# A change to a kernel

A Trainium2 kernel in raw Bass. Each change is traced through the code before it is run; then its result is given, and at the end why.

## The inputs

From the reference program:

~~~python
kernel_name = 'mk_adaln_d1_jaxref_r8_0d9c51'
~~~

The reference program's inputs, by name, type and shape:

~~~text
L0_attn_x: float32 [2, 1024, 256]
L0_attn_Wq: float32 [256, 256]
L0_attn_bq: float32 [256]
L0_attn_Wk: float32 [256, 256]
L0_attn_bk: float32 [256]
L0_attn_Wv: float32 [256, 256]
L0_attn_bv: float32 [256]
L0_attn_Wo: float32 [256, 256]
L0_attn_bo: float32 [256]
L0_ffn_gate_w: float32 [32, 256]
L0_ffn_w1: float32 [32, 256, 176]
L0_ffn_w2: float32 [32, 176, 256]
L0_ffn_w3: float32 [32, 256, 176]
L0_ffn_sw1: float32 [256, 352]
L0_ffn_sw2: float32 [352, 256]
L0_ffn_sw3: float32 [256, 352]
L0_c: float32 [2, 256]
L0_wmod: float32 [256, 1536]
~~~

## The kernel

This version passes the check below. Parts that the changes do not touch are left out, as marked.

~~~python
from contextlib import ExitStack
import numpy as np
import concourse.bass as bass
from concourse import mybir
F32 = mybir.dt.float32
BF16 = mybir.dt.bfloat16
U32 = mybir.dt.uint32
ALU = mybir.AluOpType
ACT = mybir.ActivationFunctionType
AX = mybir.AxisListType
P = 128
B, S, D = 2, 1024, 256
T = B * S
NT = T // P
BLK = 512
NB = T // BLK
TPB = BLK // P
H, HD = 16, 16
HG = 4
NG = H // HG
DC = D // P
E, TOPK, CAP, INTER = 32, 6, 256, 176
IB = INTER - P
SI = 2 * INTER
SM = [(0, 128), (128, 128), (256, SI - 256)]
NMOD = 6
NEG = -1.0e30
EPS = 1e-5
MIN_GATE = 0.25
Q_SCALE = float(HD) ** -0.5
VW = HD + 1
NPARTS = 3
ROW_OF_KPART = (0, 3, 5)
NPROD = 6
ROW_ALIBI = NPROD * HD
ROW_NMAX = ROW_ALIBI + 3
K_MAX = ROW_NMAX
K_EXP = ROW_NMAX + 2
SLOTS = E * CAP
SPT = SLOTS // P
SPE = CAP // P
RING = 4
COL_B = 2 * P
W13 = COL_B + 64 + IB
STACKS, VRING = 3, 3
NBANKS = 7
UNITS = [(b, qb, g) for b in range(B) for qb in range(S // BLK) for g in range(NG)]
NU = len(UNITS)
MAX_TILES = 4
EXP_TILES = 3
JOB_TILES = 4
class Clocks:
    def __init__(self):
        self.free = dict.fromkeys(("PE", "ACT", "DVE", "POOL", "SP"), 0.0)
        self.at = {}
        self.parts = []
        self.ring = {}
        self.banks, self.user, self.bank_of = [0.0] * NBANKS, [None] * NBANKS, {}
# ... lines 59 to 84 left out
    def width(it):
        u = it[1]
        if it[0] == "max":
            return (it[2] + 1) * P if it[4] == UNITS[u][1] else BLK
        return BLK - max(0, it[2] - TPB * UNITS[u][1]) * P
# ... lines 90 to 109 left out
    RINGS = {"max": "M", "qk": "S"}
    DEPTH = {"M": MAX_TILES, "S": EXP_TILES, "job": JOB_TILES}
# ... lines 112 to 146 left out
def plan():
    def maxes(u):
        return [("max", u, qt, hl, half) for qt in range(TPB) for hl in range(HG) for half in range(UNITS[u][1] + 1)] + [("neg", u), ("nmax", u)]
    def exps(u):
        n, out = TPB * (UNITS[u][1] + 1), []
        for kt in range(n + 1):
            if kt < n:
                out += [("qk", u, kt, hl) for hl in range(HG)]
            if kt:
                out.append(("pv", u, kt - 1))
        return out + [("acc", u)]
    def normed(tb):
        return [("ln", tb, pr) for pr in range(2)] + [("resid", tb)]
    def project(tb):
        return [("qkp", tb, s, c) for c in range(DC) for s in range(2)] + [("vp", tb, pr) for pr in range(2)]
    def close_x(tb):
        return [("ctxT", tb, 0), ("ctxT", tb, 1), ("wo", tb, 0), ("wo", tb, 1), ("ln2s", tb), ("ln2", tb)]
    def close_h(tb):
        return [("h2T", tb, 0), ("h2T", tb, 1), ("gate", tb)]
    def close_r(tb):
        return [("route", tb, n) for n in range(5)] + [("rank", tb), ("pos", tb)]
    def shared(tb):
        return [(k, tb, m) for m in range(len(SM)) for k in ("sg", "sm")] + [("sd", tb, pr) for pr in range(2)]
    clocks, items = Clocks(), []
    def straight(part):
        for it in part:
            if it[0] != "mod":
                clocks.run(it, True)
                continue
            for k, name in enumerate(("cT", "gwT", "modT")):
                clocks.bank_of[name], clocks.user[k], clocks.banks[k] = (k, None), name, clocks.free["DVE"]
        items.extend(part)
# ... lines 179 to 217 left out
    while any(streams[:3]):
# ... lines 219 to 236 left out
        placed.add(it)
    last = NB - 1
    straight([("ctx", NU - 1), ("free",)])
    chain = close_x(last) + close_h(last) + close_r(last)
    others = streams[3] + [x for tb in range(EARLY_SHARED, NB) for x in shared(tb)]
    while chain or others:
        s = chain if chain and (not others or clocks.run(chain[0], False) < CHAIN_FIRST) else others
        if s is others and others[0][1] == last and ("h2T", last, 1) in chain:
            s = chain
        if s is others and others[0] == ("sd", last, 0) and ("tab",) not in items:
            items.append(("tab",))
        it = s.pop(0)
# ... lines 249 to 251 left out
EXTRA_GAP = 0.8
CHAIN_FIRST = 1.5
FILL_COST = 1.0
PA = 0.03
DA = 0.15
AA = 0.08
AL = 0.4
BALANCE = 0
EARLY_SHARED = 1
def load_expert(sp, e, w1, w3, w2, w13_slot, w2_slot, loaded):
    w13 = w13_slot[:, 0:DC * W13].rearrange("p (c n) -> p c n", c=DC)
    for w, k in ((w1, 0), (w3, 1)):
        src = w[bass.ds(e, 1)].rearrange("e (c p) i -> p (e c) i", p=P)
        sp.dma_start(w13[:, :, P * k:P * (k + 1)], src[:, :, 0:P]).then_inc(loaded, 16)
        sp.dma_start(w13[:, :, COL_B + 64 * k:COL_B + 64 * k + IB], src[:, :, P:INTER]).then_inc(loaded, 16)
    sp.dma_start(w2_slot[:, 0, :], w2[bass.ds(e, 1), 0:P, :].rearrange("e p d -> (e p) d")).then_inc(loaded, 16)
    sp.dma_start(w2_slot[0:IB, 1, :], w2[bass.ds(e, 1), P:INTER, :].rearrange("e p d -> (e p) d")).then_inc(loaded, 16)
LOADS_PER_EXPERT = 6
def adaln_kernel(nc, x, Wq, bq, Wk, bk, Wv, bv, Wo, bo, gate_w, w1, w2, w3, sw1, sw2, sw3, c_in, wmod,
                 alibi, ones_rows, zero_row, masks, ident_in, tri_in, iota_in, tok_in, slot_init, out):
    ITEMS, BANK_OF = plan()
# ... lines 273 to 276 left out
    VAR = {it: n for n, it in enumerate(i for i in ITEMS if i[0] in ("stat", "ln2s"))}
    READER = {"ln": "A", "qkp": "A", "vp": "D", "nmax": "A", "ctx": "D", "ctxT": "A", "wo": "D",
# ... lines 279 to 285 left out
    JOB = {n: j for j, (n, _) in enumerate(jobs)}
    seen, READ = {"A": 0, "D": 0}, []
# ... lines 288 to 290 left out
    def upto(kind, accepts):
        return max(ORD[it] + 1 for it in ITEMS if it[0] == kind and accepts(it))
    def stack_loads(u):
        return NPARTS * (2 + UNITS[u][1]) + 1
    def key_block(u, kt):
        return 2 * UNITS[u][0] + kt // TPB
    def diagonal(u, kt):
        j = kt - TPB * UNITS[u][1]
        return (j * P, True) if j >= 0 else (0, False)
    ctx = ExitStack()
    with ctx:
        def sb(name, shape, dt=F32):
            return ctx.enter_context(nc.sbuf_tensor(name, shape, dt))
        def sem(name):
            return ctx.enter_context(nc.semaphore(name))
        q_parts, k_parts = ([nc.dram_tensor(f"{n}_parts{i}", [NPARTS, NG * HD, HG, BLK], BF16, kind="Internal").ap()
                             for i in range(NB)] for n in "qk")
        h2_rows = nc.dram_tensor("h2_rows", [T + CAP, D], F32, kind="Internal").ap()
        slot_table = nc.dram_tensor("slot_table", [SLOTS, 2], F32, kind="Internal").ap()
        bank = [ctx.enter_context(nc.psum_tensor(f"bank{i}", [P, 512], F32)) for i in range(8)]
# ... lines 311 to 346 left out
        before = sb("before", [P, NT + 1, E], BF16)
# ... lines 348 to 350 left out
        tab = sb("tab", [P, SPT, 2])
        tab_ix = sb("tab_ix", [P, SPT], U32)
        tab_w = sb("tab_w", [P, B, SPT])
        with ExitStack() as early:
            wm = early.enter_context(nc.sbuf_tensor("wm", [P, DC, NMOD * D], F32))
            c_rep = early.enter_context(nc.sbuf_tensor("c_rep", [P, DC * B, P], F32))
# ... lines 357 to 361 left out
        with ExitStack() as first:
            def sb1(name, shape, dt=F32):
                return first.enter_context(nc.sbuf_tensor(name, shape, dt))
# ... lines 365 to 381 left out
        w2_sb = [sb(f"w2_sb{i}", [P, 2, D]) for i in range(RING)]
        idx_st = [sb(f"idx_st{i}", [P, SPE], U32) for i in range(RING)]
        idx_add = [sb(f"idx_add{i}", [P, SPE], U32) for i in range(2)]
        wt_st = [sb(f"wt_st{i}", [P, B, SPE]) for i in range(RING)]
        gate_0 = [sb(f"gate_0{i}", [P, SPE, D]) for i in range(2)]
        gate_w_sb = [sb(f"gate_w_sb{i}", [P, SPE, D]) for i in range(2)]
        xg = [sb(f"xg{i}", [P, SPE, D]) for i in range(RING)]
        xgT = [sb(f"xgT{i}", [P, DC, CAP]) for i in range(2)]
        sigA, hidA = ([sb(f"{n}{i}", [P, CAP]) for i in range(2)] for n in ("sigA", "hidA"))
        sigB, hidB = ([sb(f"{n}{i}", [IB, CAP]) for i in range(2)] for n in ("sigB", "hidB"))
        ob = [sb(f"ob{i}", [P, SPE, D]) for i in range(2)]
        l_x = [sem(f"l_x{i}") for i in range(NB)]
        l_first, l_rest, l_c, l_wm, l_wm_rest, l_wqk, l_wvo, l_ones, l_init, l_sw, l_h2, l_scat, l_tab = (
# ... lines 395 to 397 left out
        e_w, e_x = ([sem(f"{n}{i}") for i in range(RING)] for n in ("e_w", "e_x"))
        e_added, pool_at, add_ix = sem("e_added"), sem("pool_at"), sem("add_ix")
        dve_chain, act_chain, pool_chain = sem("dve_chain"), sem("act_chain"), sem("pool_chain")
        job_full = sem("job_full")
        job_read = {"A": sem("job_read_act"), "D": sem("job_read_dve")}
        (set_up, c_exped, c_acted, wo_scaled, var_set, rstd_set, xhat_set, resid_set, parts_set,
         max_full, max_read, nm_set, score_full, exp_done, pv_done, ctxf_set, x2hat_set, h2_set, nlmax_set, sexp_set,
         member_set, slots_set, route_step, ranks_set, sig_set, y_set, tabix_set, pads_set) = (sem(n) for n in (
             "set_up", "c_exped", "c_acted", "wo_scaled", "var_set", "rstd_set", "xhat_set", "resid_set", "parts_set", "max_full", "max_read", "nm_set", "score_full", "exp_done", "pv_done", "ctxf_set",
             "x2hat_set", "h2_set", "nlmax_set", "sexp_set", "member_set", "slots_set", "route_step", "ranks_set", "sig_set", "y_set", "tabix_set", "pads_set"))
        e_staged, e_turned, e_xT, e_up, e_sig, e_hid, e_down, e_ob, e_gate0, e_gate = (sem(n) for n in (
            "e_staged", "e_turned", "e_xT", "e_up", "e_sig", "e_hid", "e_down", "e_ob", "e_gate0", "e_gate"))
        N_FIRST, N_REST = 5, 7
        block = ctx.enter_context(nc.Block())
        def wait_read(eng, name):
            r, n = READ[JOB[name]]
            eng.wait_ge(job_read[r], n)
        def wait_full(eng, name):
            eng.wait_ge(job_full, JOB[name] + 1)
        @block.sync
        def _(sp):
# ... lines 419 to 508 left out
            with sp.Fori(1, E // RING) as i:
                for r in range(RING):
                    sp.wait_ge(e_down, (i - 1) * RING + r + 1)
                    load_expert(sp, i * RING + r, w1, w3, w2, w13_sb[r], w2_sb[r], e_w[r])
            sp.wait_ge(e_added, 16 * SPE * E)
        @block.tensor
        def _(pe):
            def begin(name):
                k, before = BANK_OF[name]
                if before is not None and before[0] == "max":
                    pe.wait_ge(max_read, ORD[before] + 1)
                elif before is not None and before[0] == "qk":
                    pe.wait_ge(exp_done, ORD[before] + 1)
                elif before is not None:
                    wait_read(pe, before)
                return bank[k]
# ... lines 525 to 527 left out
            for it in ITEMS:
# ... lines 529 to 616 left out
                elif kind == "pv":
# ... lines 618 to 625 left out
                    if kt == TPB:
                        wait_read(pe, ("vp", kb, 1))
                    last = kt == TPB * (UNITS[u][1] + 1) - 1
                    for hl in range(HG):
                        ins = pe.matmul(pv_bank[32 * hl:32 * hl + VW, q0:BLK],
                                        v_aug[kb % VRING][:, kt % TPB, HG * UNITS[u][2] + hl, :],
                                        p_t[:, m % 2, hl, q0:BLK], start=(kt == 0), stop=last)
                    ins.then_inc(pv_done, 1)
                elif kind == "ctx":
# ... lines 635 to 715 left out
            def turn(i, r):
                e = i * RING + r
                pe.wait_ge(e_x[r], 32 * i + 32)
                if not (isinstance(e, int) and e < 2):
                    pe.wait_ge(e_xT, e - 1)
                for c in range(DC):
                    for s in range(SPE):
                        ins = pe.transpose(bank[6 + r % 2][:, (SPE * c + s) * P:(SPE * c + s + 1) * P],
                                           xg[r][:, s, c * P:(c + 1) * P], ident[:, :])
                ins.then_inc(e_turned, 1)
            def up(i, r):
                e = i * RING + r
                pe.wait_ge(e_w[r], 16 * LOADS_PER_EXPERT * i + 16 * LOADS_PER_EXPERT)
                pe.wait_ge(e_xT, e + 1)
                if not (isinstance(e, int) and e < 2):
                    pe.wait_ge(e_hid, e - 1)
                a_bank, c_bank = bank[2 * (r % 2)], bank[2 * (r % 2) + 1]
# ... lines 733 to 741 left out
            def down(i, r):
                e = i * RING + r
                pe.wait_ge(e_hid, e + 1)
                if not (isinstance(e, int) and e < 2):
                    pe.wait_ge(e_ob, e - 1)
                for s in range(SPE):
                    o = bank[4 + r % 2][:, D * s:D * (s + 1)]
                    pe.matmul(o, hidA[r % 2][:, s * P:(s + 1) * P], w2_sb[r][:, 0, :], start=True, stop=False)
                    ins = pe.matmul(o, hidB[r % 2][:, s * P:(s + 1) * P], w2_sb[r][0:IB, 1, :], start=False, stop=True)
                ins.then_inc(e_down, 1)
            turn(0, 0)
            def body(i, first=False, last=False):
                for r in range(RING):
                    if not (last and r == RING - 1):
                        turn(i + (r + 1) // RING, (r + 1) % RING)
                    up(i, r)
                    if not (first and r == 0):
                        down(i if r else i - 1, (r - 1) % RING)
            body(0, first=True)
            with pe.Fori(1, E // RING - 1) as i:
                body(i)
            body(E // RING - 1, last=True)
            down(E // RING - 1, RING - 1)
        @block.scalar
        def _(act):
# ... lines 767 to 836 left out
            def sigs(i, r):
                e = i * RING + r
                act.wait_ge(e_up, e + 1)
                if not (isinstance(e, int) and e < 2):
                    act.wait_ge(e_hid, e - 1)
                act.activation(sigA[r % 2][:, :], bank[2 * (r % 2)][:, 0:CAP], ACT.Silu)
                act.activation(sigB[r % 2][:, :], bank[2 * (r % 2) + 1][0:IB, 0:CAP], ACT.Silu).then_inc(e_sig, 1)
            def gates(i, r):
                e = i * RING + r
                act.wait_ge(e_staged, e + 1)
                if not (isinstance(e, int) and e < 2):
                    act.wait_ge(e_gate, e - 1)
                for s in range(SPE):
                    ins = act.activation(gate_0[r % 2][:, s, :], gb[:, 0, :], ACT.Copy, scale=wt_st[r][:, 0, s:s + 1])
                ins.then_inc(e_gate0, 1)
            def body(i):
                for r in range(RING):
                    gates(i, r)
                    sigs(i, r)
# ... lines 856 to 859 left out
        def _(dve):
            chain = [0]
            def link(ins):
                chain[0] += 1
                ins.then_inc(dve_chain, 1)
                dve.wait_ge(dve_chain, chain[0])
            def split(it):
                n = ORD[it]
                wait_read(dve, it)
                v, pt = v32[:, n % 2, :], parts[:, n % 2, :, :]
                if n:
                    dve.wait_ge(parts_set, n)
                link(dve.tensor_tensor(res[:, :], v, pt[:, 0, :], ALU.subtract))
                link(dve.tensor_copy(pt[:, 1, :], res[:, :]))
                dve.tensor_tensor(pt[:, 2, :], res[:, :], pt[:, 1, :], ALU.subtract).then_inc(parts_set, 1)
            def gate_of(dst, src):
                link(dve.tensor_scalar(sign2[:, :], src, 0.0, 2.0, ALU.is_ge, ALU.mult))
                link(dve.tensor_scalar(sign[:, :], sign2[:, :], -1.0, None, ALU.add))
                link(dve.tensor_tensor(mag[:, :], src, sign[:, :], ALU.mult))
                return dve.scalar_tensor_tensor(out=dst, in0=mag[:, :], scalar=MIN_GATE, in1=sign[:, :],
                                                op0=ALU.max, op1=ALU.mult)
            def row_stats(tiles, into, n):
                if n:
                    dve.wait_ge(var_set, n)
                for i in range(TPB):
                    ins = dve.bn_stats(stats[:, i, :], x_sb[:, tiles + i, :])
                link(ins)
                for i in range(TPB):
                    ins = dve.bn_aggr(into[:, tiles + i, :], stats[:, i, :])
                ins.then_inc(var_set, 1)
# ... lines 890 to 893 left out
            for it in ITEMS:
# ... lines 895 to 913 left out
                elif kind == "row":
                    _, b, k = it
                    wait_full(dve, it)
                    jb = bank[BANK_OF[it][0]]
                    if k == 0:
                        dve.tensor_copy(sb_row[:, b, :], jb[:, D:2 * D])
                        gate_of(ga[:, b, :], jb[:, 0:D]).then_inc(job_read["D"], 1)
                    else:
                        dve.tensor_scalar(cb1[:, b, :], jb[:, 0:D], 1.0, None, ALU.add)
                        gate_of(gb[:, b, :], jb[:, D:2 * D]).then_inc(job_read["D"], 1)
                elif kind == "ln":
                    _, tb, pr = it
                    n = ORD[it]
                    dve.wait_ge(rstd_set, VAR[("stat", tb)] + 1)
                    if n >= 2:
                        wait_full(dve, ("ln", tb - 1, pr))
                    for i in range(2):
                        t = TPB * tb + 2 * pr + i
                        ins = dve.tensor_scalar(xhat[:, n % 2, i, :], x_sb[:, t, :], mv[:, t, 0:1], rstd[:, t:t + 1],
                                                ALU.subtract, ALU.mult)
                    ins.then_inc(xhat_set, 1)
                elif kind == "qkp":
                    split(it)
                elif kind == "vp":
                    _, tb, pr = it
                    wait_full(dve, it)
                    if pr == 0:
                        if tb == 0:
                            dve.wait_ge(set_up, 1)
                            dve.wait_ge(l_rest, 16 * N_REST)
                        if tb >= VRING:
                            dve.wait_ge(pv_done, upto("pv", lambda i: key_block(i[1], i[2]) == tb - VRING))
                    for i in range(2):
                        ins = dve.tensor_tensor(v_aug[tb % VRING][:, 2 * pr + i, :, 0:HD],
                                                bank[BANK_OF[it][0]][:, D * i:D * (i + 1)].rearrange("p (h d) -> p h d", h=H),
                                                bv_row[:, :].rearrange("p (h d) -> p h d", h=H), ALU.add)
                    ins.then_inc(job_read["D"], 1)
                elif kind == "max":
                    _, u, qt, hl, half = it
                    w = (qt + 1) * P if half == UNITS[u][1] else BLK
                    dve.wait_ge(max_full, ORD[it] + 1)
                    dve.reduce_max(rmax[:, half, qt, hl:hl + 1], bank[BANK_OF[it][0]][:, 0:w], AX.X).then_inc(max_read, 1)
                elif kind == "neg":
                    u = it[1]
                    dve.wait_ge(max_read, upto("max", lambda i: i[1] == u))
                    if u:
                        wait_full(dve, ("nmax", u - 1))
                    m = rmax[:, 0]
                    if UNITS[u][1]:
                        m = rmax1[:, :, :]
                        link(dve.tensor_tensor(m, rmax[:, 0], rmax[:, 1], ALU.max))
                    link(dve.tensor_scalar(nm[:, :, 0, :], m, -1.0, None, ALU.mult))
                    dve.scalar_tensor_tensor(out=nm[:, :, 1, :], in0=m, scalar=-1.0, in1=nm[:, :, 0, :],
                                             op0=ALU.mult, op1=ALU.subtract).then_inc(nm_set, 1)
                elif kind == "acc":
                    u = it[1]
                    dve.wait_ge(pv_done, upto("pv", lambda i: i[1] == u))
                    if u:
                        wait_full(dve, ("ctx", u - 1))
                    dve.tensor_copy(ctx_f[:, :], pv_bank[:, :]).then_inc(ctxf_set, 1)
                elif kind == "ctx":
                    u = it[1]
                    g = UNITS[u][2]
                    wait_full(dve, it)
                    if g == 0 and u:
                        wait_full(dve, ("ctxT", u // NG - 1, 1))
                    jb = bank[BANK_OF[it][0]][:, :].rearrange("p (t h d) -> p t h d", t=TPB, h=HG)
                    link(dve.reciprocal(ctx_r[:, :, :, :], jb[:, :, :, HD:HD + 1]))
                    dve.tensor_tensor(ctx_tok[:, :, HG * HD * g:HG * HD * (g + 1)].rearrange("p t (h d) -> p t h d", h=HG),
                                      jb[:, :, :, 0:HD], ctx_r[:, :, :, :].to_broadcast([P, TPB, HG, HD]),
                                      ALU.mult).then_inc(job_read["D"], 1)
                elif kind == "wo":
                    _, tb, pr = it
                    wait_full(dve, it)
                    dve.wait_ge(resid_set, tb + 1)
                    xs = x_sb[:, TPB * tb + 2 * pr:TPB * tb + 2 * pr + 2, :]
                    dve.tensor_tensor(xs, bank[BANK_OF[it][0]][:, :].rearrange("p (t d) -> p t d", t=2), xs,
                                      ALU.add).then_inc(job_read["D"], 1)
                elif kind == "ln2s":
                    wait_read(dve, ("wo", it[1], 1))
                    row_stats(TPB * it[1], mv2, VAR[it])
                elif kind == "ln2":
                    tb = it[1]
                    dve.wait_ge(rstd_set, VAR[("ln2s", tb)] + 1)
                    if tb:
                        dve.wait_ge(l_h2, 16 * tb)
                        wait_full(dve, ("h2T", tb - 1, 1))
                    for i in range(TPB):
                        t = TPB * tb + i
                        ins = dve.tensor_scalar(h2[:, i, :], x_sb[:, t, :], mv2[:, t, 0:1], rstd2[:, t:t + 1],
                                                ALU.subtract, ALU.mult)
                    ins.then_inc(x2hat_set, 1)
                    if tb == NB - 1:
                        h2b = lambda v: v[:, tb // 2:tb // 2 + 1, :].to_broadcast([P, TPB, D])
                        dve.wait_ge(x2hat_set, tb + 1)
                        link(dve.tensor_tensor(h2[:, :, :], h2[:, :, :], h2b(cb1), ALU.mult))
                        dve.tensor_tensor(h2[:, :, :], h2[:, :, :], h2b(sb_row), ALU.add).then_inc(h2_set, 1)
                elif kind == "gate":
                    wait_full(dve, it)
                    jb = bank[BANK_OF[it][0]][:, 0:TPB * E].rearrange("p (t e) -> p t e", t=TPB)
                    dve.tensor_copy(lg[:, :, :], jb).then_inc(job_read["D"], 1)
                    wait_read(dve, it)
                    dve.tensor_reduce(nlmax[:, :], lg[:, :, :], AX.X, ALU.max, negate=True).then_inc(nlmax_set, 1)
                elif kind == "route":
                    _, tb, n = it
                    if n:
                        dve.wait_ge(route_step, 5 * tb + n)
                    if n == 0:
                        dve.wait_ge(sexp_set, tb + 1)
                        if tb:
                            dve.wait_ge(slots_set, tb)
                        link(dve.reciprocal(rsum[:, :], esum[:, :]))
                        for i in range(TPB):
                            ins = dve.tensor_scalar(score[:, i, :], sc_exp[:, i, :], rsum[:, i:i + 1], None, ALU.mult)
                    elif n == 1:
                        for i in range(TPB):
                            ins = dve.max(top[:, i, :], score[:, i, :])
                    elif n == 2:
                        for i in range(TPB):
                            ins = dve.max_index(topi[:, i, :], top[:, i, :], score[:, i, :])
                    elif n == 3:
                        dve_copy = dve.tensor_copy(topf[:, :, :], topi[:, :, :])
                        link(dve_copy)
                        for i in range(TPB):
                            ins = dve.tensor_tensor(onehot[:, i, :, :],
                                                    iota_e[:, :].rearrange("p (a e) -> p a e", a=1).to_broadcast([P, TOPK, E]),
                                                    topf[:, i, 0:TOPK].rearrange("p (k a) -> p k a", a=1)
                                                    .to_broadcast([P, TOPK, E]), ALU.is_equal)
                    else:
                        if tb:
                            wait_full(dve, ("pos", tb - 1))
                        with nc.allow_low_precision(reason="counts up to one are exact"):
                            ins = dve.tensor_reduce(member[:, :, :], onehot[:, :, :, :].rearrange("p t k e -> p t e k"),
                                                    AX.X, ALU.add)
                    ins.then_inc(route_step, 1)
                elif kind == "pos":
                    tb = it[1]
                    wait_full(dve, it)
                    jb = bank[BANK_OF[it][0]]
                    for i in range(TPB):
                        ins = dve.tensor_tensor(onepos[:, i, :, :], onehot[:, i, :, :],
                                                jb[:, E * i:E * (i + 1)].rearrange("p (a e) -> p a e", a=1)
                                                .to_broadcast([P, TOPK, E]), ALU.mult)
                    ins.then_inc(job_read["D"], 1)
                    wait_read(dve, it)
                    dve.tensor_reduce(posk[:, :, :], onepos[:, :, :, :], AX.X, ALU.add).then_inc(ranks_set, 1)
                elif kind == "sg":
                    _, tb, m = it
                    n, rn = ORD[it], SM[m][1]
                    dve.wait_ge(sig_set, n + 1)
                    dve.scalar_tensor_tensor(out=s_act[0:rn, n % 2, :], in0=s_act[0:rn, n % 2, :], scalar=1.0,
                                             in1=bank[BANK_OF[it][0]][0:rn, :], op0=ALU.add, op1=ALU.mult)\
                       .then_inc(job_read["D"], 1)
                elif kind == "sm":
                    _, tb, m = it
                    n, rn = ORD[it], SM[m][1]
                    wait_full(dve, it)
                    wait_read(dve, ("sg", tb, m))
                    if m == 0 and tb:
                        wait_full(dve, ("sd", tb - 1, 1))
                    dve.tensor_tensor(s_hid[0:rn, m, :], s_act[0:rn, n % 2, :], bank[BANK_OF[it][0]][0:rn, :],
                                      ALU.mult).then_inc(job_read["D"], 1)
                elif kind == "tab":
                    dve.wait_ge(l_tab, 16)
                    link(dve.tensor_scalar(tab_w[:, 1, :], tab[:, :, 0], float(S), None, ALU.is_ge))
                    link(dve.tensor_tensor(tab_w[:, 1, :], tab_w[:, 1, :], tab[:, :, 1], ALU.mult))
                    dve.tensor_tensor(tab_w[:, 0, :], tab[:, :, 1], tab_w[:, 1, :], ALU.subtract)
                    dve.tensor_copy(tab_ix[:, :], tab[:, :, 0]).then_inc(tabix_set, 1)
                elif kind == "sd":
                    _, tb, pr = it
                    n = ORD[it]
                    wait_full(dve, it)
                    if n >= 2:
                        dve.wait_ge(l_y[n % 2], 16 * (n // 2))
                    wait_read(dve, ("wo", tb, 1))
                    if n:
                        dve.wait_ge(y_set, n)
                    for i in range(2):
                        ins = dve.scalar_tensor_tensor(out=y_init[:, n % 2, i, :], in0=bank[BANK_OF[it][0]][:, D * i:D * (i + 1)],
                                                       scalar=0.5, in1=gb[:, tb // 2, :], op0=ALU.mult, op1=ALU.mult)
                    ins.then_inc(job_read["D"], 1)
                    wait_read(dve, it)
                    t = TPB * tb + 2 * pr
                    dve.tensor_tensor(y_init[:, n % 2, :, :], y_init[:, n % 2, :, :], x_sb[:, t:t + 2, :],
                                      ALU.add).then_inc(y_set, 1)
            def keep_xT(i, r):
                e = i * RING + r
                dve.wait_ge(e_turned, e + 1)
                if not (isinstance(e, int) and e < 2):
                    dve.wait_ge(e_up, e - 1)
                dve.tensor_copy(xgT[r % 2][:, :, :], bank[6 + r % 2][:, :].rearrange("p (c t) -> p c t", c=DC))\
                   .then_inc(e_xT, 1)
            def hids(i, r):
                e = i * RING + r
                dve.wait_ge(e_sig, e + 1)
                if not (isinstance(e, int) and e < 2):
                    dve.wait_ge(e_down, e - 1)
                dve.tensor_tensor(hidA[r % 2][:, :], sigA[r % 2][:, :], bank[2 * (r % 2)][:, CAP:2 * CAP], ALU.mult)
                dve.tensor_tensor(hidB[r % 2][:, :], sigB[r % 2][:, :], bank[2 * (r % 2) + 1][64:64 + IB, 0:CAP],
                                  ALU.mult).then_inc(e_hid, 1)
            def gates(i, r):
                e = i * RING + r
                dve.wait_ge(e_gate0, e + 1)
                if not (isinstance(e, int) and e < 2):
                    dve.wait_ge(e_ob, e - 1)
                for s in range(SPE):
                    ins = dve.scalar_tensor_tensor(out=gate_w_sb[r % 2][:, s, :], in0=gb[:, 1, :], scalar=wt_st[r][:, 1, s:s + 1],
                                                   in1=gate_0[r % 2][:, s, :], op0=ALU.mult, op1=ALU.add)
                ins.then_inc(e_gate, 1)
            def weigh(i, r):
                e = i * RING + r
                dve.wait_ge(e_down, e + 1)
                dve.wait_ge(e_gate, e + 1)
                if not (isinstance(e, int) and e < 2):
                    dve.wait_ge(e_added, 16 * SPE * (e - 1))
                dve.tensor_tensor(ob[r % 2][:, :, :], bank[4 + r % 2][:, :].rearrange("p (s d) -> p s d", s=SPE),
                                  gate_w_sb[r % 2][:, :, :], ALU.mult).then_inc(e_ob, 1)
            keep_xT(0, 0)
            def body(i, first=False, last=False):
                for r in range(RING):
                    if not (last and r == RING - 1):
                        keep_xT(i + (r + 1) // RING, (r + 1) % RING)
                    gates(i, r)
                    hids(i, r)
                    if not (first and r == 0):
                        weigh(i if r else i - 1, (r - 1) % RING)
            body(0, first=True)
            with dve.Fori(1, E // RING - 1) as i:
                body(i)
            body(E // RING - 1, last=True)
            weigh(E // RING - 1, RING - 1)
        @block.gpsimd
        def _(pool):
            chain = [0]
            def link(ins):
                chain[0] += 1
                ins.then_inc(pool_chain, 1)
                pool.wait_ge(pool_chain, chain[0])
            link(pool.memset(neg_half[:, :], -0.5))
            pool.memset(before[:, 0, :], 0.0)
            for v in v_aug:
                pool.memset(v[:, :, :, HD:VW], 1.0)
            pool.memset(zero_b[:, :], 0.0).then_inc(set_up, 1)
            for it in ITEMS:
                kind = it[0]
                if kind in ("stat", "ln2s"):
                    into, mvx = (rstd, mv) if kind == "stat" else (rstd2, mv2)
                    t = slice(TPB * it[1], TPB * (it[1] + 1))
                    pool.wait_ge(var_set, VAR[it] + 1)
                    link(pool.tensor_scalar(var_e[:, t], mvx[:, t, 1], 1.0, EPS, ALU.mult, ALU.add))
                    pool.tensor_tensor(into[:, t], var_e[:, t], neg_half[:, :], ALU.pow).then_inc(rstd_set, 1)
                elif kind == "ln2" and it[1] < NB - 1:
                    tb = it[1]
                    pool.wait_ge(x2hat_set, tb + 1)
                    h2b = lambda v: v[:, tb // 2:tb // 2 + 1, :].to_broadcast([P, TPB, D])
                    link(pool.tensor_tensor(h2[:, :, :], h2[:, :, :], h2b(cb1), ALU.mult))
                    pool.tensor_tensor(h2[:, :, :], h2[:, :, :], h2b(sb_row), ALU.add).then_inc(h2_set, 1)
                elif kind == "wog":
                    wait_read(pool, ("row", B - 1, 1))
                    pool.wait_ge(l_wvo, 32)
                    pool.wait_ge(l_rest, 16 * N_REST)
                    for b in range(B):
                        for c in range(DC):
                            pool.tensor_tensor(wo_g[:, b, c, :], wo_sb[:, c, :], ga[:, b, :], ALU.mult)
                        ins = pool.tensor_tensor(ga_bo[:, b, :], bo_row[:, :], ga[:, b, :], ALU.mult)
                    ins.then_inc(wo_scaled, 1)
                    pool.wait_ge(wo_scaled, 1)
                    pool.wait_ge(xhat_set, 2)
                    for i in range(TPB):
                        ins = pool.tensor_tensor(x_sb[:, i, :], x_sb[:, i, :], ga_bo[:, 0, :], ALU.add)
                    ins.then_inc(resid_set, 1)
                elif kind == "resid" and it[1]:
                    tb = it[1]
                    pool.wait_ge(xhat_set, 2 * (tb + 1))
                    for i in range(TPB):
                        t = TPB * tb + i
                        ins = pool.tensor_tensor(x_sb[:, t, :], x_sb[:, t, :], ga_bo[:, tb // 2, :], ALU.add)
                    ins.then_inc(resid_set, 1)
                elif kind == "rank":
                    tb = it[1]
                    pool.wait_ge(route_step, 5 * (tb + 1))
                    for i in range(TPB):
                        t = TPB * tb + i
                        ins = pool.tensor_tensor(before[:, t + 1, :], before[:, t, :], member[:, i, :], ALU.add)
                        if i < TPB - 1:
                            link(ins)
                    ins.then_inc(member_set, 1)
                elif kind == "pos":
                    tb = it[1]
                    pool.wait_ge(ranks_set, tb + 1)
                    pool.wait_ge(member_set, tb + 1)
                    link(pool.tensor_scalar(upper[:, :, :], posk[:, :, :], float(P), float(1 - P * SPT), ALU.is_ge, ALU.mult))
                    link(pool.tensor_scalar(addr[:, :, :], posk[:, :, :], float(SPT), None, ALU.mult))
                    link(pool.tensor_tensor(addr[:, :, :], addr[:, :, :], upper[:, :, :], ALU.add))
                    link(pool.tensor_scalar(upper[:, :, :], posk[:, :, :], float(CAP), float(2 * SLOTS), ALU.is_ge, ALU.mult))
                    link(pool.tensor_tensor(addr[:, :, :], addr[:, :, :], upper[:, :, :], ALU.add))
                    link(pool.tensor_scalar(upper[:, :, :], topf[:, :, 0:TOPK], float(SPE), None, ALU.mult))
                    link(pool.tensor_tensor(addr[:, :, :], upper[:, :, :], addr[:, :, :], ALU.add))
                    pool.tensor_copy(slot_ix[:, tb, :, :], addr[:, :, :])
                    pool.tensor_copy(payload[:, tb, :, :, 1], top[:, :, 0:TOPK])
                    pool.tensor_copy(payload[:, tb, :, :, 0],
                                     tok_id[:, TPB * tb:TPB * (tb + 1)].rearrange("p (t a) -> p t a", a=1)
                                     .to_broadcast([P, TPB, TOPK])).then_inc(slots_set, 1)
                    pool.wait_ge(slots_set, tb + 1)
                    pool.wait_ge(l_init, 48)
                    for i in range(TPB):
                        for k in range(TOPK):
                            pool.indirect_dma_start(
                                slot_table, bass.IndirectOffsetOnAxis(ap=slot_ix[:, tb, i, k:k + 1], axis=0),
                                payload[:, tb, i, k, :], None, bounds_check=SLOTS - 1, oob_is_err=False).then_inc(l_scat, 16)
                elif kind == "free":
                    wait_read(pool, ("ctx", NU - 1))
                    pool.wait_ge(exp_done, total["qk"])
                    for r in range(RING):
                        ins = pool.memset(w13_sb[r][:, 0:DC * W13].rearrange("p (c n) -> p c n", c=DC)[:, :, COL_B + IB:COL_B + 64], 0.0)
                    ins.then_inc(pads_set, 1)
            pool.wait_ge(tabix_set, 1)
            pool.wait_ge(l_h2, 16 * NB)
            def stage(i, r):
                e = i * RING + r
                if not (isinstance(e, int) and e < RING):
                    pool.wait_ge(e_turned, e - RING + 1)
                    pool.wait_ge(e_gate, e - RING + 1)
                pool.sem_inc(pool_at, 1)
                pool.tensor_copy(wt_st[r][:, :, :], tab_w[:, :, bass.ds(SPE * e, SPE)])
                pool.tensor_copy(idx_st[r][:, :], tab_ix[:, bass.ds(SPE * e, SPE)]).then_inc(e_staged, 1)
                pool.wait_ge(e_staged, e + 1)
                pool.sem_inc(pool_at, 1)
                for s in range(SPE):
                    pool.indirect_dma_start(xg[r][:, s, :], None, h2_rows,
                                            bass.IndirectOffsetOnAxis(ap=idx_st[r][:, s:s + 1], axis=0)).then_inc(e_x[r], 16)
            def add(i, r):
                e = i * RING + r
                pool.wait_ge(e_ob, e + 1)
                if isinstance(e, int) and e < 1:
                    for k in range(2):
                        pool.wait_ge(l_y[k], 16 * total["sd"] // 2)
                else:
                    pool.wait_ge(e_added, 16 * SPE * e)
                pool.sem_inc(pool_at, 1)
                pool.tensor_copy(idx_add[r % 2][:, :], tab_ix[:, bass.ds(SPE * e, SPE)]).then_inc(add_ix, 1)
                pool.wait_ge(add_ix, e + 1)
                pool.sem_inc(pool_at, 1)
                for s in range(SPE):
                    pool.indirect_dma_start(out, bass.IndirectOffsetOnAxis(ap=idx_add[r % 2][:, s:s + 1], axis=0),
                                            ob[r % 2][:, s, :], None, compute_op=ALU.add).then_inc(e_added, 16)
            AHEAD = 3
            for r in range(AHEAD):
                stage(0, r)
            def body(i, first=False, last=False):
                for r in range(RING):
                    if not (last and r >= RING - AHEAD):
                        stage(i + (r + AHEAD) // RING, (r + AHEAD) % RING)
                    if not (first and r == 0):
                        add(i if r else i - 1, (r - 1) % RING)
            body(0, first=True)
            with pool.Fori(1, E // RING - 1) as i:
                body(i)
            body(E // RING - 1, last=True)
            add(E // RING - 1, RING - 1)
def constants():
    bf = np.dtype("bfloat16")
    slope = np.float32(2.0 ** (-8.0 / H)) ** np.arange(1, H + 1, dtype=np.float32)
    bias = slope[:, None] * np.arange(1 - S, 1, dtype=np.float32)[None, :]
    alibi = []
    for _ in range(3):
        alibi.append(bias.astype(bf))
        bias = bias - alibi[-1].astype(np.float32)
    q, k = np.arange(P)[:, None], np.arange(P)[None, :]
    masks = np.stack([np.where(k > q, NEG, 0.0), np.where(q > k, NEG, 0.0), (q == k) * 1.0]).astype(bf)
    tri = np.stack([(q < k) * 1.0, np.ones((P, P))], axis=1).astype(bf)
    slot = np.zeros((P, E, SPE, 2), np.float32)
    slot[..., 0] = T + np.arange(SPE)[None, None, :] * P + np.arange(P)[:, None, None]
    return {
        "alibi": np.stack(alibi).reshape(3, NG, HG, S // BLK, BLK).transpose(0, 1, 3, 2, 4),
        "ones_rows": np.ones((3, S // BLK, HG, BLK), bf), "zero_row": np.zeros((1, D), np.float32),
        "masks": masks, "ident": np.eye(P, dtype=np.float32)[None], "tri": tri,
        "iota": np.tile(np.arange(E, dtype=np.float32), (P, 1)),
        "tok": (np.arange(P)[:, None] + P * np.arange(NT)[None, :]).astype(np.float32),
        "slot_init": slot.reshape(SLOTS, 2),
    }
_INS = ["L0_attn_x", "L0_attn_Wq", "L0_attn_bq", "L0_attn_Wk", "L0_attn_bk", "L0_attn_Wv", "L0_attn_bv", "L0_attn_Wo",
        "L0_attn_bo", "L0_ffn_gate_w", "L0_ffn_w1", "L0_ffn_w2", "L0_ffn_w3", "L0_ffn_sw1", "L0_ffn_sw2", "L0_ffn_sw3",
        "L0_c", "L0_wmod"]
def kernel(**inputs):
    import numpy as _np
    import concourse.bacc as _bacc
    from concourse import mybir as _mybir
    from concourse.bass_utils import run_bass_kernel_spmd as _run
    nc = _bacc.Bacc("TRN2", target_bir_lowering=False, num_devices=1)
    arrays, args = {}, []
    data = {n: _np.asarray(inputs[n]) for n in _INS}
    data["L0_attn_x"] = data["L0_attn_x"].reshape(T, D)
    for n in ("Wq", "Wk", "bq", "bk"):
        a = data["L0_attn_" + n]
        data["L0_attn_" + n] = _np.swapaxes(a.reshape(a.shape[:-1] + (NG, HG, HD)), -1, -2).reshape(a.shape)
    for name, a in {**data, **constants()}.items():
        a = _np.ascontiguousarray(a)
        arrays[f"in_{name}"] = a
        args.append(nc.dram_tensor(f"in_{name}", a.shape, _mybir.dt.from_np(a.dtype), kind="ExternalInput").ap())
    args.append(nc.dram_tensor("out_0", (T + CAP, D), _mybir.dt.float32, kind="ExternalOutput").ap())
    adaln_kernel(nc, *args)
    r = _run(nc, [arrays], core_ids=[0])
    return r.results[0]["out_0"][0:T].reshape(B, S, D)
~~~

## The check

Each version is built for the chip and then run in the instruction-level simulator with its race detector on. The run must end, and the outputs must be finite and agree with the reference within bounds. A version can fail by a data race, a semaphore race, a deadlock, NaN or inf, wrong values, a read of memory that it has not written, or a refusal by the build. The simulator fills memory that was never written with NaN and refuses most reads of bytes that still belong to an earlier tile.

## Change 1, to the kernel above

~~~diff
--- before.py
+++ after.py
@@ -1111,6 +1111,13 @@
                 dve.tensor_tensor(hidA[r % 2][:, :], sigA[r % 2][:, :], bank[2 * (r % 2)][:, CAP:2 * CAP], ALU.mult)
                 dve.tensor_tensor(hidB[r % 2][:, :], sigB[r % 2][:, :], bank[2 * (r % 2) + 1][64:64 + IB, 0:CAP],
                                   ALU.mult).then_inc(e_hid, 1)
+            def stage(i, r):
+                e = i * RING + r
+                if not (isinstance(e, int) and e < RING):
+                    dve.wait_ge(e_turned, e - RING + 1)
+                    dve.wait_ge(e_gate, e - RING + 1)
+                dve.tensor_copy(wt_st[r][:, :, :], tab_w[:, :, bass.ds(SPE * e, SPE)])
+                dve.tensor_copy(idx_st[r][:, :], tab_ix[:, bass.ds(SPE * e, SPE)]).then_inc(e_staged, 1)
             def gates(i, r):
                 e = i * RING + r
                 dve.wait_ge(e_gate0, e + 1)
@@ -1126,8 +1133,12 @@
                 dve.wait_ge(e_gate, e + 1)
                 if not (isinstance(e, int) and e < 2):
                     dve.wait_ge(e_added, 16 * SPE * (e - 1))
+                dve.tensor_copy(idx_add[r % 2][:, :], tab_ix[:, bass.ds(SPE * e, SPE)]).then_inc(add_ix, 1)
                 dve.tensor_tensor(ob[r % 2][:, :, :], bank[4 + r % 2][:, :].rearrange("p (s d) -> p s d", s=SPE),
                                   gate_w_sb[r % 2][:, :, :], ALU.mult).then_inc(e_ob, 1)
+            dve.wait_ge(tabix_set, 1)
+            for r in range(RING):
+                stage(0, r)
             keep_xT(0, 0)
             def body(i, first=False, last=False):
                 for r in range(RING):
@@ -1135,6 +1146,8 @@
                         keep_xT(i + (r + 1) // RING, (r + 1) % RING)
                     gates(i, r)
                     hids(i, r)
+                    if not last:
+                        stage(i + 1, r)
                     if not (first and r == 0):
                         weigh(i if r else i - 1, (r - 1) % RING)
             body(0, first=True)
@@ -1229,15 +1242,11 @@
                     ins.then_inc(pads_set, 1)
             pool.wait_ge(tabix_set, 1)
             pool.wait_ge(l_h2, 16 * NB)
-            def stage(i, r):
+            def gather(i, r):
                 e = i * RING + r
+                pool.wait_ge(e_staged, e + 1)
                 if not (isinstance(e, int) and e < RING):
                     pool.wait_ge(e_turned, e - RING + 1)
-                    pool.wait_ge(e_gate, e - RING + 1)
-                pool.sem_inc(pool_at, 1)
-                pool.tensor_copy(wt_st[r][:, :, :], tab_w[:, :, bass.ds(SPE * e, SPE)])
-                pool.tensor_copy(idx_st[r][:, :], tab_ix[:, bass.ds(SPE * e, SPE)]).then_inc(e_staged, 1)
-                pool.wait_ge(e_staged, e + 1)
                 pool.sem_inc(pool_at, 1)
                 for s in range(SPE):
                     pool.indirect_dma_start(xg[r][:, s, :], None, h2_rows,
@@ -1250,8 +1259,6 @@
                         pool.wait_ge(l_y[k], 16 * total["sd"] // 2)
                 else:
                     pool.wait_ge(e_added, 16 * SPE * e)
-                pool.sem_inc(pool_at, 1)
-                pool.tensor_copy(idx_add[r % 2][:, :], tab_ix[:, bass.ds(SPE * e, SPE)]).then_inc(add_ix, 1)
                 pool.wait_ge(add_ix, e + 1)
                 pool.sem_inc(pool_at, 1)
                 for s in range(SPE):
@@ -1259,11 +1266,11 @@
                                             ob[r % 2][:, s, :], None, compute_op=ALU.add).then_inc(e_added, 16)
             AHEAD = 3
             for r in range(AHEAD):
-                stage(0, r)
+                gather(0, r)
             def body(i, first=False, last=False):
                 for r in range(RING):
                     if not (last and r >= RING - AHEAD):
-                        stage(i + (r + AHEAD) // RING, (r + AHEAD) % RING)
+                        gather(i + (r + AHEAD) // RING, (r + AHEAD) % RING)
                     if not (first and r == 0):
                         add(i if r else i - 1, (r - 1) % RING)
             body(0, first=True)
~~~

### Trace

1. The diff, hunk by hunk.
 - DVE, before `gates`: a new `stage(i, r)` writes `wt_st[r]` from `tab_w` and `idx_st[r]` from `tab_ix`. It waits on `e_turned` and `e_gate` and increments `e_staged`.
 - DVE `weigh`: a new copy into `idx_add[r % 2]` increments `add_ix`, placed before the `ob` multiply.
 - DVE, before `keep_xT(0, 0)`: `dve.wait_ge(tabix_set, 1)` and `stage(0, r)` for r = 0..3.
 - DVE `body`: `stage(i + 1, r)` after `hids`, under `if not last`.
 - Pool: `stage` becomes `gather`, which waits on `e_staged` and on `e_turned`. Its two copies, its `e_gate` wait and one `sem_inc(pool_at, 1)` are gone.
 - Pool `add`: the `idx_add` copy and one `sem_inc(pool_at, 1)` are gone; the wait on `add_ix` stays.
 - Pool prologue and `body` call `gather`. No tensor, PSUM bank or shape is added.

2. Operands. `wt_st[r]` is `[P, 2, 2]` fp32, and `tab_w[:, :, bass.ds(SPE * e, SPE)]` is `[P, 2, 2]` fp32. `idx_st[r]` and `idx_add` are `[P, 2]` U32, with a `[P, 2]` U32 source. All are in SBUF, which DVE reads and writes. The Trainium skill says the Vector engine computes in fp32, exact for integers only below 2^24. The valid row ids go to at most T + CAP - 1 = 2303, so the copy is exact.

3. Index range. SPT = 8192 / 128 = 64. The last staged expert is 31 (i = 7, r = 3): start 62, end 64. In `Fori(1, 7)`, i runs 1..6 and stages i + 1 = 2..7; `body(0)` stages group 1 and the prologue group 0. The last body stages nothing. That makes 32 increments of `e_staged`, one per expert in order. In `weigh` with r = 0, e = 4(i - 1) + 3, at least 3, so the start is at least 6. The bounds hold.

4. First read of `tab_w` and `tab_ix` on DVE. The writer is the `tab` item, on DVE too, and a DVE read directly after a DVE write needs a semaphore. `dve.tensor_copy(tab_ix...)` carries `.then_inc(tabix_set, 1)`, and `dve.wait_ge(tabix_set, 1)` stands before the first `stage`. The other unlinked writer, `tab_w[:, 0, :]`, was issued earlier on the strict-FIFO DVE queue, and several items' work may follow `tab`. Half 1 was linked. Is the queue order enough for half 0? Pool's old read rested on the same increment, and the copy after it has finished when the wait passes, with an intervening DVE op in place. The read is ordered.

5. Overwriting `wt_st[r]`. At DVE body position e, `stage` writes for expert e + 4. Earlier readers are ACT `gates(e)` and DVE `gates(e)`. DVE waits `e_gate >= (e+4)-4+1 = e+1`. `e_gate` comes from DVE `gates(e)`, which waited for `e_gate0 >= e+1`, so ACT's reads are finished. For e = 0: stage of 4 waits `e_gate >= 1`, set by the `gates(0, 0)` issued just before. No cycle.

6. Overwriting `idx_st[r]`. Its reader is the gather of expert e. `e_turned >= e+1` requires PE to pass `e_x[r] >= 32 * i + 32`, which is both gather DMAs in full. The index bytes are then free. This wait is already met, since `keep_xT(e)` passed it one position earlier.

7. Reads of the staged data. `gather` waits `e_staged >= e+1`, whose increment is on the second copy, after `wt_st` in queue order. ACT `gates` waits the same. DVE `gates(e)` reads `wt_st[r]` behind `e_gate0 >= e+1`, which follows ACT's wait on `e_staged >= e+1`, so the DVE write and read are joined through semaphores.

8. Waits removed from Pool. `e_gate >= e-3` protected `wt_st`, which Pool no longer writes. `xg[r]` is still protected by `e_turned >= e-RING+1`. `tabix_set` and `l_h2` waits still precede the first gather from `h2_rows`.

9. ACT may now start `gates(0, 0)` without Pool's `l_h2 >= 64`. Does this expose an aliased buffer? `gate_0`, `wt_st` and `idx_st` are allocated after the `first` group. `e_staged` now follows every DVE item: the last `sd`, `pv_done`, `ctx`, and `l_tab`, which brings the table back. The only wait lost is for the last store out of `h2`, which matters only if `h2` shares bytes with them. The allocation of `h2` is left out. `h2` is used after `free`, the point where the pad columns of `w13_sb` are cleared. The printed lines show no overlap, so no fault is charged here.

10. `idx_add`. `weigh(e)` waits `e_added >= 32(e-1)` before the new copy. `add` of e waits for `e_added >= 32e` before it issues, so at most one add is in flight. Passing 32(e-1) therefore means adds 0..e-2 landed in full and no later add filled the count. The buffer e % 2 was last read by add e-2. For e = 0 and 1 the buffers are fresh. Example e = 5: wait 128, four adds complete, buffer 1 last used by add 3. Closed by `dve.wait_ge(e_added, 16 * SPE * (e - 1))`.

11. Does Pool see the right `idx_add`? `pool.wait_ge(add_ix, e + 1)` remains, and DVE issues one increment per `weigh`, 32 in total. The copy is issued before the `ob` multiply that gives `e_ob`. There is one incrementing engine for `add_ix` and one for `e_staged`, so no mixed increments.

12. Deadlock, first trips. DVE stages 0..3, so `e_staged` = 4. Pool gathers 0, 1, 2. PE turns 0. DVE `keep_xT(0)`, then `keep_xT(1)`, `gates(0)`, `hids(0)`, `stage(1, 0)` giving 5. Pool in body position 0 issues gather 3 (`e_staged >= 4`, held). At position 1 it issues gather 4: `e_staged >= 5` and `e_turned >= 1`. DVE at position 1 needs turn 2, whose gather is already issued, then `weigh(0)`; add 0 follows.

13. Middle trip, e = 14. DVE needs turn 15; Pool gathered 15 at position 12. Pool at position 12 also wants `e_ob >= 12`, given by `weigh(11)` at DVE position 12. `weigh(13)` at position 14 waits `e_added >= 384`, adds 0..11, issued through Pool position 12. Pool position 12 needs gather 15: `e_staged >= 16`, reached at DVE position 11. Nothing points forward.

14. Last trip. Pool body 7 gathers only 31 at r = 0, with `e_staged >= 32` reached at DVE position 27. Adds 27..31 follow `weigh` 27..31. Both engines end and SP's `16 * SPE * E` = 1024 is met.

15. `pool_at` loses two increments per expert. No printed line waits on it. SP and part of ACT are left out, so this cannot be closed fully. The DVE copies with register offsets follow register-valued waits with no such increment between. SP has a register wait directly before a register-offset DMA. No rule forbids the DVE form, though the builder's treatment is a residual risk.

16. Weighing. No fault is found. The riskiest new access is DVE's `idx_add` overwrite while adds are in flight, closed by the `e_added` wait together with Pool's serial adds. The remaining doubts are unseen uses of `pool_at` and the build of the dynamic DVE slices. The forecast is a pass.

Verdict before the run: it passes the check (chance of passing: 80 in 100).

### Result

The version passed the check.

## Why change 1 passed

A near version failed with a data race:

~~~text
RaceCondition: Single-core race (core 0)
WRITE(wt_st0) without proper synchronization with prior op READ(wt_st0) which is DVE instruction #838, but this WRITE is only synchronized with DVE instructions through #836.
Prior Instruction I-7052 : DVE TensorScalarPtr wait:S[e_gate0]>=1 out=[dt.float32@gate_w_sb0_set:[[512, 128], [1, 256]]] in=[dt.float32@gb_set+256:[[512, 128], [1, 256]], dt.float32@wt_st0_set+2:[[4, 128], [1, 1]], dt.float32@gate_00_set:[[512, 128], [1, 256]]] op0=AluOpType.mult reverse0=False op1=AluOpType.add reverse1=False apply_transpose=False is_tensor_scalar_addr=False is_scalar_tensor_tensor=True is_tensor_tensor_scan=False negate_second_output=False 
[cut]
~~~

From that version to this one:

~~~diff
--- before.py
+++ after.py
@@ -1116,4 +1116,5 @@
                 if not (isinstance(e, int) and e < RING):
                     dve.wait_ge(e_turned, e - RING + 1)
+                    dve.wait_ge(e_gate, e - RING + 1)
                 dve.tensor_copy(wt_st[r][:, :, :], tab_w[:, :, bass.ds(SPE * e, SPE)])
                 dve.tensor_copy(idx_st[r][:, :], tab_ix[:, bass.ds(SPE * e, SPE)]).then_inc(e_staged, 1)
~~~

The weakest place is DVE's new write of `wt_st[r]` in `stage`, which stands on the same queue as its last reader, the `scalar_tensor_tensor` in DVE `gates`, with only the two `hids` multiplies between. Queue order alone does not count for the checker here; a wait that covers the read, or an explicit drain, must stand between. `dve.wait_ge(e_gate, e - RING + 1)` is that wait: `e_gate` is incremented by the last instruction of `gates(i, r)`. For expert 4 it needs 1, which `gates(0, 0)` gives.

The near version lacks exactly this line and keeps `dve.wait_ge(e_turned, e - RING + 1)`, which speaks of PE's transposes and Pool's gather only. Its message names the pair: the WRITE of `wt_st0` against the READ by DVE instruction #838, a `TensorScalarPtr` that waits on `e_gate0` and writes `gate_w_sb0`. That is the s = 0 instruction of `gates(0, 0)`: `wt_st0_set+2` is `wt_st[0][:, 1, 0:1]`, and `gate_w_sb0` is written from its start. The s = 1 instruction after it carries the `e_gate` increment, so a wait on `e_gate` covers both reads. Synchronization reached only #836.

The same wait also covers ACT's reads of `wt_st[r]`, since `gates` on DVE first waits for `e_gate0`. In the kernel before the change the copy ran on Pool, which waited on `e_gate` too. The deciding rule comes from the message; the skill pages agree only that same-engine order is no completion guarantee for a read after a write.

On a chip. No chip run of this version is shown, and a pass in the simulator leaves that open.

The trace in hindsight. Step 5 decided it: it names the readers of `wt_st[r]` and the `e_gate` wait that the near version lacks. Step 9 does not name the `exp_done` wait that Pool passed in its `free` item before staging; it relies on DVE's own `pv_done` and `ctx` items coming before the new copies, and the PE waits that would tie `pv_done` to `exp_done` are left out of the print. The run reported no race there. Step 4 leaned partly on an intervening DVE op for `tab_w[:, 0, :]`; the run reported no race there. Steps 9 and 15 rested on left-out allocations and on unseen uses of `pool_at`. The result settles both doubts for the simulator and the build.

To carry over. When a buffer refill moves onto the engine that also reads the buffer, check that a wait that covers that engine's own last read, or an explicit drain, still stands before it, not only waits that cover the other consumers.
